# Layernorm apply and the expansion of the inverse row sums moved from the Vector engine to GpSimd in the batch pipeline

A Trainium2 kernel in raw Bass, reviewed for correctness before it was run.

## The reference

~~~python
import numpy as np
import jax
import jax.numpy as jnp
def _softmax(x, axis=-1):
    return jax.nn.softmax(x, axis=axis)
def _gelu(x):
    return jax.nn.gelu(x, approximate=True)
def _silu(x):
    return jax.nn.silu(x)
def _sigmoid(x):
    return jax.nn.sigmoid(x)
def _layernorm(x, axis=-1, eps=1e-05):
    m = jnp.mean(x, axis=axis, keepdims=True)
    v = jnp.var(x, axis=axis, keepdims=True)
    return (x - m) / jnp.sqrt(v + eps)
def _scatter_add(tgt, idx, src, axis=0):
    return tgt.at[idx].add(src)
def _segment_sum(src, seg, n):
    return jax.ops.segment_sum(src, seg, n)
kernel_name = 'mk_xattn_ffn_d1_seqx_r4_185b08'
def setup_inputs(seed: int=0):
    np.random.seed(seed)
    _w = jnp.asarray
    def _rec_inputs():
        import jax
        import jax.numpy as jnp
        _rk = jax.random.key(seed)
        x = -0.0002928 + 1 * jax.random.normal(jax.random.fold_in(_rk, 1), (8, 512, 256), jnp.float32)
        _lenS = 512 - jax.random.randint(jax.random.fold_in(_rk, 7), (8,), 0, max(1, 512 // 4) + 1, jnp.int32)
        _lenS2 = 512 - jax.random.randint(jax.random.fold_in(_rk, 8), (8,), 0, max(1, 512 // 4) + 1, jnp.int32)
        _ctx_1024P = jax.random.normal(jax.random.fold_in(_rk, 11), (8, 16, 256), jnp.float32)
        _ctx_1024c = jax.random.dirichlet(jax.random.fold_in(_rk, 511), 0.3 * jnp.ones((16,), jnp.float32), (8, 512))
        _ctx_1024t = jnp.einsum('bsk,bkd->bsd', _ctx_1024c, _ctx_1024P)
        _ctx_1024t = _ctx_1024t * jax.lax.rsqrt(jnp.mean(jnp.square(_ctx_1024t)) + 1e-12) * 0.953939
        ctx_1024 = -1.39393e-06 + 0.999914 * (_ctx_1024t + 0.3 * jax.random.normal(jax.random.fold_in(_rk, 611), (8, 512, 256), jnp.float32))
        fside_1xSxS2_0 = 0.000675642 + 1.00031 * jax.random.normal(jax.random.fold_in(_rk, 12), (1, 512, 512), jnp.float32)
        _validS = jnp.arange(512)[None, :] < _lenS[:, None]
        _validS2 = jnp.arange(512)[None, :] < _lenS2[:, None]
        _causal = jnp.tril(jnp.ones((512, 512), dtype=bool))
        mask_BxS2_bk0 = jnp.logical_not(jnp.broadcast_to(_validS2[:, :], (8, 512)))
        return (x, ctx_1024, fside_1xSxS2_0, mask_BxS2_bk0)
    x, ctx_1024, fside_1xSxS2_0, mask_BxS2_bk0 = _rec_inputs()
    def _L0_xattn_setup():
        import jax, jax.numpy as jnp
        import numpy as np
        EMBED_DIM = 256
        NUM_HEADS = 16
        HEAD_DIM = EMBED_DIM // NUM_HEADS
        SCALING = float(HEAD_DIM * 1.0) ** (-0.5)
        NEG_INF = float(np.finfo(np.float32).min)
        key = jax.random.key(seed)
        ks = jax.random.split(key, 8)
        B, T, S, E = (2, 512, 512, EMBED_DIM)
        return {'query': jax.random.normal(ks[0], (B, T, E), jnp.float32), 'key': jax.random.normal(ks[1], (B, S, E), jnp.float32), 'value': jax.random.normal(ks[2], (B, S, E), jnp.float32), 'attn_bias': jax.random.normal(ks[3], (1, T, S), jnp.float32), 'key_padding_mask': jax.random.randint(ks[4], (B, S), 0, 2).astype(bool), 'in_proj_w': jax.random.normal(ks[5], (3 * E, E), jnp.float32) * E ** (-0.5), 'in_proj_b': jnp.zeros((3 * E,), jnp.float32), 'out_proj_w': jax.random.normal(ks[6], (E, E), jnp.float32) * E ** (-0.5), 'out_proj_b': jnp.zeros((E,), jnp.float32)}
    _L0_xattn_all = _L0_xattn_setup()
    _L0_xattn_in = {k: v for k, v in _L0_xattn_all.items() if k in ('in_proj_w', 'in_proj_b', 'out_proj_w', 'out_proj_b')}
    del _L0_xattn_all
    def _L0_ffn_setup():
        import jax, jax.numpy as jnp
        import numpy as np
        BLOCK = 16
        _GRID = jnp.array([0.0, 0.5, 1.0, 1.5, 2.0, 3.0, 4.0, 6.0], dtype=jnp.float32)
        _MID = jnp.array([0.25, 0.75, 1.25, 1.75, 2.5, 3.5, 5.0], dtype=jnp.float32)
        def fp4_quant_dequant(x):
            shape = x.shape
            xb = x.reshape(shape[:-1] + (shape[-1] // BLOCK, BLOCK))
            scale = jnp.max(jnp.abs(xb), axis=-1, keepdims=True) / 6.0
            scale = jnp.maximum(scale, jnp.float32(1e-12))
            xn = xb / scale
            idx = jnp.searchsorted(_MID, jnp.abs(xn))
            q = _GRID[idx] * jnp.sign(xn) * scale
            return q.reshape(shape)
        def fp4_linear(x, w):
            xq = fp4_quant_dequant(x)
            wq = fp4_quant_dequant(w)
            return jnp.einsum('bsk,nk->bsn', xq, wq)
        key = jax.random.key(seed)
        k1, k2, k3, k4 = jax.random.split(key, 4)
        H, I = (256, 704)
        x = jax.random.normal(k1, (4, 1024, H), dtype=jnp.float32)
        w_gate = jax.random.normal(k2, (I, H), dtype=jnp.float32) * 0.02
        w_up = jax.random.normal(k3, (I, H), dtype=jnp.float32) * 0.02
        w_down = jax.random.normal(k4, (H, I), dtype=jnp.float32) * 0.02
        return {'x': x, 'w_gate': w_gate, 'w_up': w_up, 'w_down': w_down}
    _L0_ffn_all = _L0_ffn_setup()
    _L0_ffn_in = {k: v for k, v in _L0_ffn_all.items() if k in ('w_gate', 'w_up', 'w_down')}
    del _L0_ffn_all
    return {'x': x, 'ctx_1024': ctx_1024, 'fside_1xSxS2_0': fside_1xSxS2_0, 'mask_BxS2_bk0': mask_BxS2_bk0, 'L0_xattn_in_proj_w': _L0_xattn_in['in_proj_w'], 'L0_xattn_in_proj_b': _L0_xattn_in['in_proj_b'], 'L0_xattn_out_proj_w': _L0_xattn_in['out_proj_w'], 'L0_xattn_out_proj_b': _L0_xattn_in['out_proj_b'], 'L0_ffn_w_gate': _L0_ffn_in['w_gate'], 'L0_ffn_w_up': _L0_ffn_in['w_up'], 'L0_ffn_w_down': _L0_ffn_in['w_down']}
def reference(x, ctx_1024, fside_1xSxS2_0, mask_BxS2_bk0, L0_xattn_in_proj_w, L0_xattn_in_proj_b, L0_xattn_out_proj_w, L0_xattn_out_proj_b, L0_ffn_w_gate, L0_ffn_w_up, L0_ffn_w_down):
    import jax
    import jax.numpy as jnp
    def _L0_xattn_ref(query, key, value, attn_bias, key_padding_mask, in_proj_w, in_proj_b, out_proj_w, out_proj_b):
        import jax, jax.numpy as jnp
        import numpy as np
        EMBED_DIM = 256
        NUM_HEADS = 16
        HEAD_DIM = EMBED_DIM // NUM_HEADS
        SCALING = float(HEAD_DIM * 1.0) ** (-0.5)
        NEG_INF = float(np.finfo(np.float32).min)
        B, T, E = query.shape
        S = key.shape[1]
        H, D = (NUM_HEADS, HEAD_DIM)
        w_q, w_k, w_v = (in_proj_w[:E], in_proj_w[E:2 * E], in_proj_w[2 * E:])
        b_q, b_k, b_v = (in_proj_b[:E], in_proj_b[E:2 * E], in_proj_b[2 * E:])
        q = (query @ w_q.T + b_q).reshape(B, T, H, D)
        k = (key @ w_k.T + b_k).reshape(B, S, H, D)
        v = (value @ w_v.T + b_v).reshape(B, S, H, D)
        scores = jnp.einsum('bthd,bshd->bhts', q * SCALING, k)
        scores = scores + attn_bias[None]
        scores = jnp.where(key_padding_mask[:, None, None, :], NEG_INF, scores)
        attn = jax.nn.softmax(scores, axis=-1)
        out = jnp.einsum('bhts,bshd->bthd', attn, v).reshape(B, T, E)
        return out @ out_proj_w.T + out_proj_b
    def _L0_ffn_ref(x, w_gate, w_up, w_down):
        import jax, jax.numpy as jnp
        import numpy as np
        BLOCK = 16
        _GRID = jnp.array([0.0, 0.5, 1.0, 1.5, 2.0, 3.0, 4.0, 6.0], dtype=jnp.float32)
        _MID = jnp.array([0.25, 0.75, 1.25, 1.75, 2.5, 3.5, 5.0], dtype=jnp.float32)
        def fp4_quant_dequant(x):
            shape = x.shape
            xb = x.reshape(shape[:-1] + (shape[-1] // BLOCK, BLOCK))
            scale = jnp.max(jnp.abs(xb), axis=-1, keepdims=True) / 6.0
            scale = jnp.maximum(scale, jnp.float32(1e-12))
            xn = xb / scale
            idx = jnp.searchsorted(_MID, jnp.abs(xn))
            q = _GRID[idx] * jnp.sign(xn) * scale
            return q.reshape(shape)
        def fp4_linear(x, w):
            xq = fp4_quant_dequant(x)
            wq = fp4_quant_dequant(w)
            return jnp.einsum('bsk,nk->bsn', xq, wq)
        gate = fp4_linear(x, w_gate)
        y = fp4_linear(x, w_up)
        h = jax.nn.silu(gate) * y
        return fp4_linear(h, w_down)
    x = x + _L0_xattn_ref(_layernorm(x, axis=-1), ctx_1024, ctx_1024, fside_1xSxS2_0, mask_BxS2_bk0, L0_xattn_in_proj_w, L0_xattn_in_proj_b, L0_xattn_out_proj_w, L0_xattn_out_proj_b)
    x = x + _L0_ffn_ref(_layernorm(x, axis=-1), L0_ffn_w_gate, L0_ffn_w_up, L0_ffn_w_down)
    return x
_drawn_inputs = setup_inputs
def setup_inputs(seed=0):
    import zlib
    import numpy as np
    out = dict(_drawn_inputs(seed))
    spreads = {'L0_xattn_in_proj_b': (0.0, 0.1), 'L0_xattn_out_proj_b': (0.0, 0.1)}
    factors = {}
    for name, (base, spread) in spreads.items():
        noise = np.random.default_rng([zlib.crc32(name.encode()), seed]).standard_normal(out[name].shape)
        drawn = base * np.exp(spread * noise) if base else spread * noise
        out[name] = jnp.asarray(drawn.astype(out[name].dtype))
    for name, factor in factors.items():
        out[name] = (out[name] * factor).astype(out[name].dtype)
    return out
~~~

## The kernel before

This version passed the check below.

Parts that the change does not touch are left out, as marked.

~~~python
from contextlib import ExitStack
import concourse.bass as bass
from concourse import mybir
P = 128
F32 = mybir.dt.float32
F32R = mybir.dt.float32r
U32 = mybir.dt.uint32
U8 = mybir.dt.uint8
ALU = mybir.AluOpType
ACT = mybir.ActivationFunctionType
AX = mybir.AxisListType
H, D = 16, 16
BLOCK = 16
MASKED = -(2.0 ** 100)
BIG = 3.0e38
LN_EPS = 1e-5
MIN_SCALE = 1e-12
MAGIC = 1.5 * 2.0 ** 22
TIE_DOWN = 1.0 + 2.0 ** -22
def xattn_ffn(nc, x, ctx, bias, mask, w_in, b_in, w_out, b_out, w_gate, w_up, w_down, out):
    B, S, E = x.shape
    I = w_gate.shape[0]
    NT = S // P
    EC = E // P
    SC = S // P
    TILES = 32
    UNIT = 8
    ROWS = B * NT
    IC = -(-I // P)
    ILAST = I - (IC - 1) * P
    NXB, NHB = E // BLOCK, I // BLOCK
    SCALE = float(D) ** -0.5
# ... lines 33 to 38 left out
    with cx:
        def sb(name, shape, dt=F32):
            return cx.enter_context(nc.sbuf_tensor(name, shape, dt))
        def sem(name):
            return cx.enter_context(nc.semaphore(name))
# ... lines 44 to 63 left out
        RING = 8
# ... lines 65 to 67 left out
        mask_neg = cut(S)
        xn = cut(NT, E)
        xnT = cut(EC, S)
        ctx_n = cut(NT, E)
# ... lines 72 to 76 left out
        row_sum = cut(EC, NT * 8)
        inv_sum = cut(NT * 8)
        inv_exp = cut(NT, 8, D)
        inv_T = cut(S)
        w_inT = cut(EC, 3 * E)
# ... lines 82 to 90 left out
        stats = sb("stats", [P, NT, 6])
        mean_var = sb("mean_var", [P, NT, 2])
        var_eps = sb("var_eps", [P, NT])
        rstd = sb("rstd", [P, NT])
        stats2 = sb("stats2", [P, 2, 6])
        mean_var_b = sb("mean_var_b", [P, NT, 2])
# ... lines 97 to 105 left out
        GU = 2 * I
        w_guT = cut(EC, GU)
        w_dnT = cut(IC, E)
        QW = 2 * IC * E + 2 * I
# ... lines 110 to 134 left out
        psum = cx.enter_context(nc.psum_tensor("psum", [P, 8, 512], F32))
        ps_score, ps_T, ps_O, ps_misc = psum[:, 0:3, :], psum[:, 3:6, :], psum[:, 6, :], psum[:, 7, :]
        PV_AT = (0, 2, 4, 5)
        T_LAG = 5
        TAKE_LAG = 5
# ... lines 140 to 154 left out
        pv_ready = sem("pv_ready")
        tp_ready, tp_taken = sem("tp_ready"), sem("tp_taken")
        q_ready, q_taken = sem("q_ready"), sem("q_taken")
        k_ready, k_taken = sem("k_ready"), sem("k_taken")
        v_ready, v_taken = sem("v_ready"), sem("v_taken")
        r_ready, r_taken = sem("r_ready"), sem("r_taken")
        o_ready, o_taken = sem("o_ready"), sem("o_taken")
        q_high, q_low = sem("q_high"), sem("q_low")
# ... lines 163 to 165 left out
        maskneg_ready = sem("maskneg_ready")
        stats_step, meanvar_ready = sem("stats_step"), sem("meanvar_ready")
        vareps_step, rstd_ready = sem("vareps_step"), sem("rstd_ready")
        xn_ready = sem("xn_ready")
        xbo_ready = sem("xbo_ready")
        inv_step, inv_ready = sem("inv_step"), sem("inv_ready")
        oT_ready = sem("oT_ready")
        stats2_step, meanvar2_ready = sem("stats2_step"), sem("meanvar2_ready")
# ... lines 174 to 192 left out
        def batches(eng, body):
# ... lines 194 to 196 left out
            body(B - 1)
        def plain(eng):
            eng.sem_inc(waited, 1)
        def is_first(b):
            return isinstance(b, int) and b == 0
        def is_last(b):
            return isinstance(b, int) and b == B - 1
        def tile_of(j):
            u, jj = j // UNIT, j % UNIT
            return u, u // 2, u % 2, (u // 2) * 2 + jj // 4, jj % 4
        def bank_of(j):
            j = j % TILES
# ... lines 209 to 220 left out
        def live(m):
            return not isinstance(m, int) or 0 <= m < ROWS
        def one(m):
            return bass.ds(m, 1)
        @block.sync
        def _(sp):
            sp.dma_start(w_nat[:, 0:6, :], w_in.rearrange("(c p) e -> p c e", p=P)).then_inc(w_in_sem, 16)
            sp.dma_start(w_nat[:, 6:8, :], w_out.rearrange("(c p) e -> p c e", p=P)).then_inc(w_in_sem, 16)
            sp.dma_start(x1[:, 0:NT, :], x_v[:, 0:NT, :]).then_inc(x0_in, 16)
            sp.dma_start(ctx_n[:, :, :], ctx_v[:, 0]).then_inc(ctx_in, 16)
            with nc.allow_non_contiguous_dma(reason="biases, 4 bytes a row"):
                sp.dma_start(b_qk[:, :], b_in[0:2 * E].rearrange("(c p) -> p c", p=P)).then_inc(small_in, 16)
            sp.dma_start(bv_bc, b_in[2 * E:3 * E].rearrange("(o e) -> o e", o=1).to_broadcast([P, E])).then_inc(small_in, 16)
            sp.dma_start(bo_bc, b_out.rearrange("(o e) -> o e", o=1).to_broadcast([P, E])).then_inc(small_in, 16)
            sp.dma_start(mask_u8[:, :], mask[0:1, :].to_broadcast([P, S])).then_inc(mask_in, 16)
            for h in range(2):
                sp.dma_start(bias_m[:, 2 * h:2 * h + 2, :], bias_v[:, 2 * h:2 * h + 2, :]).then_inc(bias_in[h], 16)
            sp.dma_start(x1[:, NT:ROWS, :], x_v[:, NT:ROWS, :]).then_inc(xrest_in, 16)
            def stack(n_oct, o, n_tiles_free):
                wait(sp, q_low, n_oct)
                plain(sp)
                wait(sp, score_ready, n_tiles_free)
                plain(sp)
                for j in range(4):
                    rows = slice(32 * j, 32 * j + 32)
# ... lines 246 to 248 left out
                wait(sp, k_low, n_oct)
                plain(sp)
                for j in range(4):
                    rows = slice(32 * j, 32 * j + 32)
# ... lines 253 to 256 left out
            def body(b):
                if not is_last(b):
                    nb = b + 1
                    wait(sp, tp_ready, 4 * b + 4)
                    plain(sp)
                    sp.dma_start(ctx_n[:, :, :], ctx_v[:, one(nb)].rearrange("p o t e -> p (o t) e")).then_inc(ctx_in, 16)
                    wait(sp, maskneg_ready, b + 1)
                    plain(sp)
                    sp.dma_start(mask_u8[:, :], mask[one(nb), :].to_broadcast([P, S])).then_inc(mask_in, 16)
                stack(2 * b + 2, 1, b * 2 * TILES)
                if not is_last(b):
                    stack(2 * b + 3, 0, b * 2 * TILES + TILES)
                    for h in range(2):
                        sp.wait_ge(biased, b * 2 * TILES + TILES + (2 * h + 2) * UNIT)
                        plain(sp)
                        sp.dma_start(bias_m[:, 2 * h:2 * h + 2, :], bias_v[:, 2 * h:2 * h + 2, :]).then_inc(bias_in[h], 16)
            batches(sp, body)
# ... lines 274 to 277 left out
                    sp.wait_ge(g_pad, 1)
                sp.dma_start(w_gu_nat[:, g, 0:IC - 1, :], w[0:(IC - 1) * P, :].rearrange("(c p) e -> p c e", p=P)).then_inc(g_in, 16)
                sp.dma_start(w_gu_nat[0:ILAST, g, IC - 1, :], w[(IC - 1) * P:I, :]).then_inc(g_in, 16)
            sp.dma_start(w_dn_nat[:, :, :], w_down.rearrange("(c p) n -> p c n", p=P)).then_inc(g_in, 16)
            def step(n, par):
                m = n - 4
                if live(m):
                    wait(sp, fout_ready, m + 1)
                    plain(sp)
                    sp.dma_start(out_v[:, one(m), :].rearrange("p o e -> p (o e)"), f_out[:, par, :]).then_inc(stored[par], 16)
            ffn_loop(sp, step)
            for par in range(2):
                sp.wait_ge(stored[par], 16 * (ROWS // 2))
        @block.gpsimd
        def _(pool):
            pool.memset(ident[:, :], 0.0).then_inc(const_step, 1)
            pool.memset(eps_t[:, :], LN_EPS).then_inc(const_step, 1)
            pool.memset(neg_half[:, :], -0.5).then_inc(const_step, 1)
            pool.wait_ge(const_step, 3)
            pool.affine_select(out=ident[:, :], in_=ident[:, :], compare_op=ALU.not_equal, fill=1.0,
                               base=0, pattern=[[-1, P]], channel_multiplier=1).then_inc(ident_ready, 1)
            pool.memset(vpad, 0.0).then_inc(vpad_zero, 1)
            def rstd_of(n_batch):
                pool.wait_ge(meanvar_ready, 4 * n_batch)
                pool.tensor_tensor(var_eps[:, :], mean_var[:, :, 1], eps_t[:, :], ALU.add).then_inc(vareps_step, 1)
                pool.wait_ge(vareps_step, n_batch)
                pool.tensor_tensor(rstd[:, :], var_eps[:, :], neg_half[:, :], ALU.pow).then_inc(rstd_ready, 1)
            def rstd2_of(b):
                pool.wait_ge(meanvar2_ready, 4 * (b + 1))
                pool.tensor_tensor(var_eps2[:, :], mean_var_b[:, :, 1], eps_t[:, :], ALU.add).then_inc(vareps2_step, 1)
                pool.wait_ge(vareps2_step, b + 1)
                pool.tensor_tensor(rstd2[:, bass.ds(b * NT, NT)], var_eps2[:, :], neg_half[:, :], ALU.pow).then_inc(rstd2_ready, 1)
                pool.wait_ge(rstd2_ready, b + 1)
            def add_bo(b):
                pool.wait_ge(xn_ready, 4 * (b + 1))
                rows = x1[:, bass.ds(b * NT, NT), :]
                pool.tensor_tensor(rows, rows, bo_bc.unsqueeze(1).to_broadcast([P, NT, E]), ALU.add).then_inc(xbo_ready, 1)
            def lows(n_oct):
                pool.wait_ge(q_high, n_oct)
                pool.tensor_tensor(ql[:, :, :], q32, qh[:, :, :].bitcast(F32), ALU.subtract).then_inc(q_low, 1)
                pool.wait_ge(k_high, n_oct)
                pool.tensor_tensor(kl[:, :], k32, kh[:, :].bitcast(F32), ALU.subtract).then_inc(k_low, 1)
            def bias_of(b):
                pool.wait_ge(maskneg_ready, b + 1)
                for tt in range(NT):
                    pool.wait_ge(bias_in[tt // 2], 16 * (b + 1))
                    pool.tensor_tensor(bias_m[:, tt, :], bias_m[:, tt, :], mask_neg, ALU.add).then_inc(bias_ready, 1)
            rstd_of(1)
            bias_of(0)
            lows(1)
            pool.wait_ge(small_in, 48)
            add_bo(0)
            def body(b):
                lows(2 * b + 2)
                if not is_last(b):
                    rstd_of(b + 2)
                    add_bo(b + 1)
                if not is_first(b):
                    rstd2_of(b - 1)
                if not is_last(b):
                    lows(2 * b + 3)
                    bias_of(b + 1)
            batches(pool, body)
            pool.wait_ge(oT_ready, 2 * B)
            pool.wait_ge(o_ready, 2 * B)
            for g in range(2):
                last = pool.memset(w_gu_nat[:, g, IC - 1, :], 0.0)
            last.then_inc(g_pad, 1)
            rstd2_of(B - 1)
            def fp4_round(y, t, ready, n_ready, done, n_step):
                pool.wait_ge(ready, n_ready)
                plain(pool)
                pool.tensor_scalar(t, t, 1.0, MAGIC, ALU.max, ALU.mult).then_inc(p_step, 1)
                pool.wait_ge(p_step, n_step + 1)
                pool.tensor_tensor(y, y, t, ALU.add).then_inc(p_step, 1)
                pool.wait_ge(p_step, n_step + 2)
                return pool.tensor_tensor(y, y, t, ALU.subtract).then_inc(done, 1)
            fp4_round(wq, wt, gw_y, 1, gw_q, 0)
            pool.wait_ge(gw_q, 1)
            pool.tensor_tensor(wq.rearrange("p (n k) -> p n k", k=BLOCK), wq.rearrange("p (n k) -> p n k", k=BLOCK),
                               w_s.unsqueeze(2).to_broadcast([P, QW // BLOCK, BLOCK]), ALU.mult).then_inc(gw_q, 1)
            base = 2
            def step(n, par):
                def steps(m_x, m_h):
                    mx = min(max(m_x, 0), ROWS) if isinstance(m_x, int) else m_x
                    mh = min(max(m_h, 0), ROWS) if isinstance(m_h, int) else m_h
                    return mx * 3 + mh * 2 + base
                m = n - 1
                if live(m):
                    fp4_round(f_hy[:, 1 - par, :], f_ht[:, 1 - par, :], fhy_ready, m + 1, fhr_ready, steps(n + 2, n - 1))
                m = n + 2
                if live(m):
# ... lines 370 to 373 left out
                    pool.tensor_tensor(f_xq[:, par, :].rearrange("p (n k) -> p n k", k=BLOCK), y.rearrange("p (n k) -> p n k", k=BLOCK),
                                       f_xs[:, par, :].unsqueeze(2).to_broadcast([P, NXB, BLOCK]), ALU.mult).then_inc(fxq_ready, 1)
            ffn_loop(pool, step)
        @block.scalar
        def _(act):
            def maskneg(b):
                act.wait_ge(mask_in, 16 * (b + 1))
                wait(act, bias_ready, 4 * b)
                act.activation(mask_neg, mask_u8[:, :], ACT.Copy, scale=MASKED).then_inc(maskneg_ready, 1)
            def take_T(bp, i):
                act.wait_ge(tp_ready, 4 * bp + i + 1)
                dst = (xnT, ctxT)[i // 2][:, i % 2, :]
                act.activation(dst, psum[:, 4 + i, :] if is_first(bp) else ps_misc, ACT.Copy).then_inc(tp_taken, 1)
            def take_q(n, o, parities=(0, 1)):
                act.wait_ge(q_ready, n + 1)
# ... lines 389 to 406 left out
            def period(b, o):
                first, last = is_first(b), is_last(b)
                n = 2 * b + o
                t0 = n * TILES
                for j in range(TILES):
                    u, half, r, tt, k = tile_of(j)
                    jj = j % UNIT
                    slot = j % RING
                    act.wait_ge(biased, t0 + j + 1)
                    act.activation(prob[:, slot, :], prob[:, slot, :], ACT.Exp, bias=neg_max[:, slot:slot + 1], scale=-1.0,
                                   accum_out=row_sum[:, o, tt * 8 + 2 * k + r:tt * 8 + 2 * k + r + 1]).then_inc(exp_ready, 1)
                    take_prob(b, o, j - TAKE_LAG, t0 + j - TAKE_LAG)
                    if (u, jj) in ((0, 3), (0, 4)) and (o == 0 or not last):
                        take_q(n + 1, 1 - o, [jj - 3])
                    if (u, jj) == (0, 7) and (o == 0 or not last):
                        take_k(n + 1, 1 - o)
                    if (u, jj) == (1, 1) and not (first and o == 0):
                        take_r(n - 1)
                    if o == 0 and not last:
                        if (u, jj) in ((2, 1), (2, 7), (3, 1), (3, 3)):
                            take_T(b + 1, ((2, 1), (2, 7), (3, 1), (3, 3)).index((u, jj)))
                    if o == 1 and not last and (u, jj) == (1, 5):
                        maskneg(b + 1)
            def take_prob(b, o, j, i):
                if j % 2 == 0 or (isinstance(i, int) and i < 0):
                    return
                jm = j % TILES
                u, half, r, tt, k = tile_of(jm)
                act.wait_ge(T_ready, i + 1)
                units = (i - jm % UNIT) // UNIT if isinstance(i, int) else (2 * b + o) * 4 + (j - jm) // UNIT + u
                wait(act, pv_ready, units - 1)
                act.activation(probT[:, u % 2, k, :, (tt % 2) * P:(tt % 2) * P + P],
                               ps_T[:, bank_of(jm)[0], :].rearrange("p (c t) -> p c t", c=SC), ACT.Copy).then_inc(T_odd, 1)
            def take_r(n):
                act.wait_ge(r_ready, n + 1)
                wait(act, oT_ready, n)
                act.activation(inv_T, ps_misc, ACT.Copy).then_inc(r_taken, 1)
# ... lines 444 to 460 left out
                    act.wait_ge(fxT_ready, m + 1)
                    wait(act, fgu_ready, m - 1)
                    act.activation(f_xqT[:, 1 - par, :, :].rearrange("p c t -> p (c t)"), ps_x[:, 0:E], ACT.Copy).then_inc(fxT_taken, 1)
                m = n - 3
                if live(m):
                    act.wait_ge(fhT_ready, m + 1)
                    wait(act, fdn_ready, m - 1)
                    act.activation(f_hqT[:, 1 - par, 0:IC - 1, :].rearrange("p c t -> p (c t)"), ps_h[:, 0:(IC - 1) * P], ACT.Copy)
                    act.activation(f_hqT[0:ILAST, 1 - par, IC - 1, :], ps_h[0:ILAST, (IC - 1) * P:IC * P], ACT.Copy).then_inc(fhT_taken, 1)
                m = n
                if live(m):
                    act.wait_ge(fgu_ready, m + 1)
                    wait(act, fh_ready, m - 1)
                    act.activation(f_sil[:, par, :], ps_gu[:, 0:I], ACT.Silu).then_inc(fsil_ready, 1)
            ffn_loop(act, step)
        @block.vector
        def _(dve):
            def layernorm_stats(bp, tiles=(0, 1, 2, 3)):
                for tt in tiles:
                    dve.bn_stats(stats[:, tt, :], x1[:, one(bp * NT + tt), :].rearrange("p o e -> p (o e)")).then_inc(stats_step, 1)
                if NT - 1 not in tiles:
                    return
                wait(dve, rstd_ready, bp)
                for tt in range(NT):
                    dve.wait_ge(stats_step, bp * NT + tt + 1)
                    plain(dve)
                    dve.bn_aggr(mean_var[:, tt, :], stats[:, tt, :]).then_inc(meanvar_ready, 1)
            def layernorm_apply(bp):
                dve.wait_ge(rstd_ready, bp + 1)
                dve.wait_ge(meanvar_ready, 4 * bp + 4)
                wait(dve, tp_ready, 4 * bp)
                for tt in range(NT):
                    dve.tensor_scalar(xn[:, tt, :], x1[:, one(bp * NT + tt), :].rearrange("p o e -> p (o e)"), mean_var[:, tt, 0:1],
                                      rstd[:, tt:tt + 1], ALU.subtract, ALU.mult).then_inc(xn_ready, 1)
            def high_q(n, o_prev, n_stacked):
                dve.wait_ge(q_taken, n + 1)
                wait(dve, stacked[o_prev], n_stacked)
                dve.tensor_copy(qh[:, :, :], q32).then_inc(q_high, 1)
            def high_k(n):
                dve.wait_ge(k_taken, n + 1)
                dve.tensor_copy(kh[:, :], k32).then_inc(k_high, 1)
            def take_v(n, o, heads=(0, 1)):
                dve.wait_ge(v_ready, n + 1)
                wait(dve, pv_ready, 4 * (n - 1))
                src = ps_misc.rearrange("p (c k r d) -> p r c k d", c=SC, r=2, d=D)
                bv = bv_bc[:, o * P:(o + 1) * P].rearrange("p (k r d) -> p r k d", r=2, d=D)
                dst = vpad[:, o].rearrange("p c (k r) m -> p r c k m", r=2)
                for r in heads:
                    last = dve.tensor_tensor(dst[:, r, :, :, r * D:(r + 1) * D], src[:, r],
                                             bv[:, r].unsqueeze(1).to_broadcast([P, SC, 4, D]), ALU.add)
                if 1 in heads:
                    last.then_inc(v_taken, 1)
            def inverse_sums(n, o):
                dve.wait_ge(exp_ready, (n + 1) * TILES)
                dve.reciprocal(inv_sum, row_sum[:, o, :]).then_inc(inv_step, 1)
                dve.wait_ge(inv_step, n + 1)
                wait(dve, r_ready, n)
                dve.tensor_copy(inv_exp.rearrange("p t h d -> p (t h) d"),
                                inv_sum.unsqueeze(2).to_broadcast([P, NT * 8, D])).then_inc(inv_ready, 1)
            def normalise(n, o):
                dve.wait_ge(r_taken, n + 1)
                dve.wait_ge(pv_ready, 4 * (n + 1))
                dve.tensor_tensor(oT[:, o, :], ps_O, inv_T, ALU.mult).then_inc(oT_ready, 1)
            def take_out(b, i, src):
                dve.wait_ge(o_ready, 2 * b + i + 1)
                dve.wait_ge(xbo_ready, b + 1)
                rows = x1[:, bass.ds(b * NT + 2 * i, 2), :].rearrange("p t e -> p (t e)")
                dve.tensor_tensor(rows, src, rows, ALU.add).then_inc(o_taken, 1)
            def out_stats(b, i):
                dve.wait_ge(o_taken, 2 * b + i + 1)
                plain(dve)
                for s in range(2):
                    dve.bn_stats(stats2[:, s, :], x1[:, one(b * NT + 2 * i + s), :].rearrange("p o e -> p (o e)")).then_inc(stats2_step, 1)
                for s in range(2):
                    dve.wait_ge(stats2_step, 4 * b + 2 * i + s + 1)
                    plain(dve)
                    dve.bn_aggr(mean_var_b[:, 2 * i + s, :], stats2[:, s, :]).then_inc(meanvar2_ready, 1)
                if i == 1:
                    dve.wait_ge(meanvar2_ready, 4 * (b + 1))
                    dve.tensor_copy(mean_var2[:, bass.ds(b * NT, NT), :], mean_var_b[:, :, :]).then_inc(mv2_copied, 1)
            def take_prob(b, o, j, i):
                if j % 2 == 1 or (isinstance(i, int) and i < 0):
                    return
                jm = j % TILES
                u, half, r, tt, k = tile_of(jm)
                dve.wait_ge(T_ready, i + 1)
                units = (i - jm % UNIT) // UNIT if isinstance(i, int) else (2 * b + o) * 4 + (j - jm) // UNIT + u
                wait(dve, pv_ready, units - 1)
                dve.tensor_copy(probT[:, u % 2, k, :, (tt % 2) * P:(tt % 2) * P + P],
                                ps_T[:, bank_of(jm)[0], :].rearrange("p (c t) -> p c t", c=SC)).then_inc(T_even, 1)
            dve.wait_ge(ident_ready, 1)
            for r in range(2):
                dve.tensor_reduce(parity[:, r:r + 1], ident.rearrange("p (k r d) -> p r k d", r=2, d=D)[:, r], op=ALU.add,
                                  axis=AX.XY).then_inc(parity_ready, 1)
            dve.wait_ge(parity_ready, 2)
            dve.tensor_scalar(parity4[:, :], parity[:, :], SCALE, None, ALU.mult).then_inc(parity_ready, 1)
            dve.wait_ge(small_in, 48)
            dve.wait_ge(parity_ready, 3)
            for o in range(EC):
                last = dve.tensor_scalar(b_q4[:, o, :], parity4[:, :], b_qk[:, o:o + 1], None, ALU.mult)
            last.then_inc(bq_ready, 1)
            dve.wait_ge(x0_in, 16)
            layernorm_stats(0)
            dve.wait_ge(wT_ready, 1)
            dve.tensor_copy(w_inT.rearrange("p c e -> p (c e)"), psum[:, 0:3, :].rearrange("p b n -> p (b n)")).then_inc(wT_taken, 1)
            layernorm_apply(0)
            high_q(0, 0, 0)
            high_k(0)
            dve.wait_ge(vpad_zero, 1)
            take_v(0, 0)
            dve.wait_ge(xrest_in, 16)
            def period(b, o):
                first, last = is_first(b), is_last(b)
                n = 2 * b + o
                t0 = n * TILES
                for j in range(TILES):
                    u, half, r, tt, k = tile_of(j)
                    jj = j % UNIT
                    slot = j % RING
                    dve.wait_ge(score_ready, t0 + j + 1)
                    dve.wait_ge(bias_ready, 4 * b + tt + 1)
                    wait(dve, T_ready, t0 + j - RING + 1)
                    plain(dve)
                    dve.tensor_tensor_reduce(out=prob[:, slot, :], in0=ps_score[:, bank_of(j)[0], :], in1=bias_m[:, tt, :], scale=-1.0,
                                             scalar=BIG, op0=ALU.add, op1=ALU.min,
                                             accum_out=neg_max[:, slot:slot + 1]).then_inc(biased, 1)
                    take_prob(b, o, j - TAKE_LAG, t0 + j - TAKE_LAG)
                    if (u, jj) == (0, 5) and (o == 0 or not last):
                        high_q(n + 1, o, 512 * (b + 1))
                    if (u, jj) == (1, 0) and (o == 0 or not last):
                        high_k(n + 1)
                    if (u, jj) == (0, 4) and not (first and o == 0):
                        inverse_sums(n - 1, 1 - o)
                    if (u, jj) == (1, 4) and not (first and o == 0):
                        normalise(n - 1, 1 - o)
                    if (u, jj) in ((1, 6), (1, 7)) and (o == 0 or not last):
                        take_v(n + 1, 1 - o, [jj - 6])
                    if o == 0 and not last:
                        if (u, jj) in ((0, 0), (0, 1), (0, 2), (0, 3)):
                            layernorm_stats(b + 1, [jj])
                        if (u, jj) == (1, 1):
                            layernorm_apply(b + 1)
                    if o == 1 and (u, jj) == (0, 2):
                        wait(dve, rstd2_ready, b)
                    if o == 0 and not first and (u, jj) in ((2, 5), (3, 7)):
                        take_out(b - 1, u - 2, ps_misc)
                    if ((o, u, jj) == (0, 2, 7) and not first) or ((o, u, jj) == (1, 0, 1) and not first):
                        out_stats(b - 1, 0 if o == 0 else 1)
            def body(b):
                period(b, 0)
                period(b, 1)
            batches(dve, body)
            for j in range(TAKE_LAG):
                take_prob(B, 0, j - TAKE_LAG, 2 * B * TILES + j - TAKE_LAG)
            inverse_sums(2 * B - 1, 1)
            normalise(2 * B - 1, 1)
            for i in range(2):
                take_out(B - 1, i, ps_score[:, i, :])
                out_stats(B - 1, i)
            count = [0]
            def link(ins):
                ins.then_inc(f_step, 1)
                count[0] = count[0] + 1
                dve.wait_ge(f_step, count[0])
            def blocks(a):
                return a.rearrange("p (n k) -> p n k", k=BLOCK)
            def fp4_scale(v, y, t, am, sr, s):
                nb = am.shape[-1]
                link(dve.tensor_reduce(am, blocks(v), op=ALU.max, axis=AX.X, apply_absolute_value=True))
                dve.tensor_scalar(s, am, 1.0 / 6.0, MIN_SCALE, ALU.mult, ALU.max)
                link(dve.tensor_scalar(sr, am, TIE_DOWN / 6.0, MIN_SCALE, ALU.mult, ALU.max))
                link(dve.reciprocal(sr, sr))
                link(dve.tensor_tensor(blocks(y), blocks(v), sr.unsqueeze(2).to_broadcast([P, nb, BLOCK]), ALU.mult))
                return dve.tensor_scalar(t.bitcast(U32), y.bitcast(U32), 0x7F800000, None, ALU.bitwise_and)
            dve.wait_ge(g_in, 16 * 5)
            fp4_scale(wq, wq, wt, w_am, w_r, w_s).then_inc(gw_y, 1)
            weights_steps = count[0]
            X_STEPS, H_STEPS = 5, 4
            def step(n, par):
# ... lines 640 to 643 left out
                if live(m):
                    dve.wait_ge(fsil_ready, m + 1)
                    wait(dve, fhy_ready, m)
                    ins = dve.tensor_tensor(f_h, f_sil[:, 1 - par, :], ps_gu[:, I:2 * I], ALU.mult)
                    ins.then_inc(fh_ready, 1)
                    dve.wait_ge(fh_ready, m + 1)
# ... lines 650 to 652 left out
                if live(m):
# ... lines 654 to 656 left out
                    dve.tensor_tensor(blocks(f_hq[:, par, :]), blocks(f_hy[:, par, :]),
                                      f_hs[:, par, :].unsqueeze(2).to_broadcast([P, nb, BLOCK]), ALU.mult).then_inc(fhq_ready, 1)
                m = n - 4
                if live(m):
                    dve.wait_ge(fdn_ready, m + 1)
                    if not (isinstance(m, int) and m < 2):
                        dve.wait_ge(stored[par], 8 * (m - par))
                    dve.tensor_tensor(f_out[:, par, :], ps_y[:, par, 0:E], x1[:, one(m), :].rearrange("p o e -> p (o e)"),
                                      ALU.add).then_inc(fout_ready, 1)
                m = n + 2
                if live(m):
# ... lines 668 to 672 left out
                    dve.wait_ge(f_step, count[0])
                    link(dve.tensor_scalar(f_xn, x1[:, one(m), :].rearrange("p o e -> p (o e)"),
                                           mean_var2[:, one(m), 0:1].rearrange("p o e -> p (o e)"), rstd2[:, one(m)], ALU.subtract, ALU.mult))
                    wait(dve, fxq_ready, m - 1)
                    fp4_scale(f_xn, f_xy[:, par, :], f_xt[:, par, :], f_xam, f_xsr, f_xs[:, par, :]).then_inc(fy_ready, 1)
            ffn_loop(dve, step)
        @block.tensor
        def _(pe):
            def transposes(out_, in_):
                return pe.transpose(out_, in_, ident[:, :])
            def make_T(bp, i, bank):
                if i < 2:
                    pe.wait_ge(xn_ready, 4 * bp + 4)
                else:
                    pe.wait_ge(ctx_in, 16 * (bp + 1))
                src = (xn, ctx_n)[i // 2]
                for tt in range(NT):
                    last = transposes(bank[:, tt * P:(tt + 1) * P], src[:, tt, (i % 2) * P:(i % 2 + 1) * P])
                last.then_inc(tp_ready, 1)
            def make_q(o, chunks=(0, 1)):
                for c in chunks:
# ... lines 694 to 708 left out
            def make_r(n):
                pe.wait_ge(inv_ready, n + 1)
                for tt in range(NT):
                    last = transposes(ps_misc[:, tt * P:(tt + 1) * P], inv_exp[:, tt].rearrange("p h d -> p (h d)"))
                last.then_inc(r_ready, 1)
            def make_out(b, i, bank, parts=(0, 1)):
                pe.wait_ge(oT_ready, 2 * b + 2)
                for s in parts:
                    tt = 2 * i + s
                    for c in range(EC):
                        last = pe.matmul(bank[:, s * E:(s + 1) * E], oT[:, c, tt * P:(tt + 1) * P], w_outT[:, c, :],
                                         start=c == 0, stop=c == EC - 1)
                if 1 in parts:
# ... lines 722 to 763 left out
            def period(b, o):
                first, last = is_first(b), is_last(b)
                n = 2 * b + o
                place["period"] = n
                t0 = n * TILES
                pe.wait_ge(stacked[o], 512 * (b + 1))
                for j in range(TILES):
                    u, half, r, tt, k = tile_of(j)
                    jj = j % UNIT
                    bank, back = bank_of(j)
                    wait(pe, biased, t0 + j - back + 1)
                    pe.matmul(ps_score[:, bank, :], q_stack[o][:, k, r, tt * P:(tt + 1) * P], k_stack[o][:, k, :],
                              start=True, stop=True).then_inc(score_ready, 1)
                    transpose_prob(j - T_LAG, t0 + j - T_LAG)
                    c = PV_AT.index(jj) if jj in PV_AT else None
                    if c is not None and not (first and o == 0 and u < 2):
                        pu, po = (u - 2) % 4, o if u >= 2 else 1 - o
                        units = 4 * n + u - 2
# ... lines 782 to 784 left out
                        values(po, pu, c, units)
                    at = (u, jj)
                    if o == 0 or not last:
                        if at == (0, 1):
                            if o == 0:
                                pe.wait_ge(v_taken, n + 1)
                            elif not first:
                                pe.wait_ge(o_taken, 2 * b)
                            pe.wait_ge(tp_taken, 4 * b + 4 if o == 0 else 4 * b + 8)
# ... lines 794 to 805 left out
                        if at == (1, 6):
                            make_v(1 - o, [2, 3])
                    if at == (1, 1) and not (first and o == 0):
                        if o == 0 or not last:
                            pe.wait_ge(k_taken, n + 2)
                        else:
                            pe.wait_ge(o_taken, 2 * b)
                        make_r(n - 1)
                    if o == 0 and not last:
                        if at == (2, 1):
                            pe.wait_ge(v_taken, n + 2)
# ... lines 817 to 824 left out
                        if at == (3, 4):
                            pe.wait_ge(tp_taken, 4 * b + 7)
                            make_T(b + 1, 3, ps_misc)
                    if o == 0 and not first:
                        if at == (2, 3):
                            pe.wait_ge(v_taken, n + 2)
                            if not last:
                                pe.wait_ge(tp_taken, 4 * b + 5)
                            make_out(b - 1, 0, ps_misc, [0])
# ... lines 834 to 918 left out
_INS = ['x', 'ctx_1024', 'fside_1xSxS2_0', 'mask_BxS2_bk0', 'L0_xattn_in_proj_w', 'L0_xattn_in_proj_b',
        'L0_xattn_out_proj_w', 'L0_xattn_out_proj_b', 'L0_ffn_w_gate', 'L0_ffn_w_up', 'L0_ffn_w_down']
def kernel(**inputs):
# ... lines 922 to 927 left out
    for name in _INS:
        a = _np.ascontiguousarray(inputs[name])
        arrays[f"in_{name}_dram"] = a
        args.append(nc.dram_tensor(f"in_{name}_dram", a.shape, _mybir.dt.from_np(a.dtype), kind="ExternalInput").ap())
    shape = inputs['x'].shape
    args.append(nc.dram_tensor("out_0_dram", shape, _mybir.dt.float32, kind="ExternalOutput").ap())
# ... lines 934 to 937 left out
~~~

## The change

The change takes two elementwise jobs off the busy Vector queue and gives them to GpSimd. `layernorm_apply` now runs on Pool after the `rstd` it needs. `inverse_sums` keeps only the reciprocal on DVE, while a new `expand_inverse` broadcasts `inv_sum` into `inv_exp` for the PE transpose. Pool's batch body is reordered so that each new job follows its inputs, and DVE gains a wait on `inv_ready` before it overwrites `inv_sum`.

~~~diff
--- before.py
+++ after.py
@@ -301,8 +301,20 @@
                 pool.wait_ge(meanvar_ready, 4 * n_batch)
                 pool.tensor_tensor(var_eps[:, :], mean_var[:, :, 1], eps_t[:, :], ALU.add).then_inc(vareps_step, 1)
                 pool.wait_ge(vareps_step, n_batch)
                 pool.tensor_tensor(rstd[:, :], var_eps[:, :], neg_half[:, :], ALU.pow).then_inc(rstd_ready, 1)
+            def layernorm_apply(bp):
+                pool.wait_ge(rstd_ready, bp + 1)
+                wait(pool, tp_ready, 4 * bp)
+                plain(pool)
+                for tt in range(NT):
+                    pool.tensor_scalar(xn[:, tt, :], x1[:, one(bp * NT + tt), :].rearrange("p o e -> p (o e)"), mean_var[:, tt, 0:1],
+                                       rstd[:, tt:tt + 1], ALU.subtract, ALU.mult).then_inc(xn_ready, 1)
+            def expand_inverse(n):
+                pool.wait_ge(inv_step, n + 1)
+                wait(pool, r_ready, n)
+                pool.tensor_scalar(inv_exp.rearrange("p t h d -> p (t h) d"), inv_sum.unsqueeze(2).to_broadcast([P, NT * 8, D]),
+                                   1.0, None, ALU.mult).then_inc(inv_ready, 1)
             def rstd2_of(b):
                 pool.wait_ge(meanvar2_ready, 4 * (b + 1))
                 pool.tensor_tensor(var_eps2[:, :], mean_var_b[:, :, 1], eps_t[:, :], ALU.add).then_inc(vareps2_step, 1)
                 pool.wait_ge(vareps2_step, b + 1)
@@ -322,23 +334,30 @@
                 for tt in range(NT):
                     pool.wait_ge(bias_in[tt // 2], 16 * (b + 1))
                     pool.tensor_tensor(bias_m[:, tt, :], bias_m[:, tt, :], mask_neg, ALU.add).then_inc(bias_ready, 1)
             rstd_of(1)
+            layernorm_apply(0)
             bias_of(0)
             lows(1)
             pool.wait_ge(small_in, 48)
             add_bo(0)
             def body(b):
+                if not is_first(b):
+                    expand_inverse(2 * b - 1)
+                if not is_last(b):
+                    rstd_of(b + 2)
                 lows(2 * b + 2)
                 if not is_last(b):
-                    rstd_of(b + 2)
+                    layernorm_apply(b + 1)
                     add_bo(b + 1)
+                expand_inverse(2 * b)
                 if not is_first(b):
                     rstd2_of(b - 1)
                 if not is_last(b):
                     lows(2 * b + 3)
                     bias_of(b + 1)
             batches(pool, body)
+            expand_inverse(2 * B - 1)
             pool.wait_ge(oT_ready, 2 * B)
             pool.wait_ge(o_ready, 2 * B)
             for g in range(2):
                 last = pool.memset(w_gu_nat[:, g, IC - 1, :], 0.0)
@@ -484,15 +503,8 @@
                 for tt in range(NT):
                     dve.wait_ge(stats_step, bp * NT + tt + 1)
                     plain(dve)
                     dve.bn_aggr(mean_var[:, tt, :], stats[:, tt, :]).then_inc(meanvar_ready, 1)
-            def layernorm_apply(bp):
-                dve.wait_ge(rstd_ready, bp + 1)
-                dve.wait_ge(meanvar_ready, 4 * bp + 4)
-                wait(dve, tp_ready, 4 * bp)
-                for tt in range(NT):
-                    dve.tensor_scalar(xn[:, tt, :], x1[:, one(bp * NT + tt), :].rearrange("p o e -> p (o e)"), mean_var[:, tt, 0:1],
-                                      rstd[:, tt:tt + 1], ALU.subtract, ALU.mult).then_inc(xn_ready, 1)
             def high_q(n, o_prev, n_stacked):
                 dve.wait_ge(q_taken, n + 1)
                 wait(dve, stacked[o_prev], n_stacked)
                 dve.tensor_copy(qh[:, :, :], q32).then_inc(q_high, 1)
@@ -511,13 +523,10 @@
                 if 1 in heads:
                     last.then_inc(v_taken, 1)
             def inverse_sums(n, o):
                 dve.wait_ge(exp_ready, (n + 1) * TILES)
+                wait(dve, inv_ready, n)
                 dve.reciprocal(inv_sum, row_sum[:, o, :]).then_inc(inv_step, 1)
-                dve.wait_ge(inv_step, n + 1)
-                wait(dve, r_ready, n)
-                dve.tensor_copy(inv_exp.rearrange("p t h d -> p (t h) d"),
-                                inv_sum.unsqueeze(2).to_broadcast([P, NT * 8, D])).then_inc(inv_ready, 1)
             def normalise(n, o):
                 dve.wait_ge(r_taken, n + 1)
                 dve.wait_ge(pv_ready, 4 * (n + 1))
                 dve.tensor_tensor(oT[:, o, :], ps_O, inv_T, ALU.mult).then_inc(oT_ready, 1)
@@ -562,9 +571,8 @@
             dve.wait_ge(x0_in, 16)
             layernorm_stats(0)
             dve.wait_ge(wT_ready, 1)
             dve.tensor_copy(w_inT.rearrange("p c e -> p (c e)"), psum[:, 0:3, :].rearrange("p b n -> p (b n)")).then_inc(wT_taken, 1)
-            layernorm_apply(0)
             high_q(0, 0, 0)
             high_k(0)
             dve.wait_ge(vpad_zero, 1)
             take_v(0, 0)
@@ -597,10 +605,8 @@
                         take_v(n + 1, 1 - o, [jj - 6])
                     if o == 0 and not last:
                         if (u, jj) in ((0, 0), (0, 1), (0, 2), (0, 3)):
                             layernorm_stats(b + 1, [jj])
-                        if (u, jj) == (1, 1):
-                            layernorm_apply(b + 1)
                     if o == 1 and (u, jj) == (0, 2):
                         wait(dve, rstd2_ready, b)
                     if o == 0 and not first and (u, jj) in ((2, 5), (3, 7)):
                         take_out(b - 1, u - 2, ps_misc)
~~~

## The check

The check is the build for the chip, then a run in the instruction-level simulator with its race detector on. The run must end, and the outputs must be finite and agree with the reference within bounds. The ways it can end:

A. it passes
B. a data race: two accesses to the same memory (SBUF, PSUM or DRAM) that nothing orders, a PSUM bank conflict among them
C. a semaphore race: a wait that different increments can meet, or an increment or clear that is not ordered with a wait and can change what the wait sees
D. deadlock or hang: instructions wait on each other for ever, whether the build finds the cycle, the simulator stops, or the run times out
E. NaN or inf turns up in an output or on the way
F. wrong values: finite, but they differ from the reference by more than the check allows
G. a read of memory that was never written or still holds another tile's data, or an access out of bounds
H. the build refuses the kernel: no space, an operand or instruction that the hardware rules do not allow, or a check of the builder such as low-precision accumulation
I. the chip stops the program with an error

## The review, before the run

**Buffers that changed engine**

- `xn`: Pool writes it after `wait(pool, tp_ready, 4 * bp)`, so the previous batch's four transposes are done. PE reads it after `xn_ready` reaches 4·bp+4. Safe.
- `rstd`: Pool writes and reads it, with `pool.wait_ge(rstd_ready, bp + 1)` between. The next write comes after `add_bo` has waited on `xn_ready`. Safe.
- `mean_var`: Pool now reads it after `rstd_ready`, while DVE's `bn_aggr` waits only for `rstd_ready >= bp`. The gap is closed transitively. `layernorm_stats(b + 1)` runs in `period(b, 0)` behind `score_ready`, and those scores need q, `xnT` and all four `xn_ready` of batch b. Safe.
- `x1`: Pool's reads follow DVE's statistics through `meanvar_ready`, and DVE has waited on `x0_in` or `xrest_in`. `add_bo` waits on `xn_ready` before it overwrites the rows. Safe.
- `inv_sum`: DVE writes after `wait(dve, inv_ready, n)`, and Pool reads after `inv_step >= n + 1`. Safe.
- `inv_exp`: Pool writes after `r_ready >= n`, and PE reads after `inv_ready >= n + 1`. Safe.

**Totals**

`xn_ready` still rises by 4 per batch. `inv_step` and `inv_ready` each rise by 1 per period. Pool calls `expand_inverse` for every n from 0 to 2B−1 exactly once. No wait exceeds its final total, so only the order remains to be checked.

**Order between the Pool and DVE queues**

Pool's body(b) is now `expand_inverse(2b-1)`, `rstd_of(b+2)`, `lows(2b+2)`, `layernorm_apply(b+1)`, `add_bo(b+1)`, `expand_inverse(2b)`, `rstd2_of(b-1)`, `lows(2b+3)`, `bias_of(b+1)`.

For b = 0:
- `rstd_of(2)` needs DVE's j = 3, and `lows(2)` needs (0,5) and (1,0). Both are reachable.
- `expand_inverse(0)` needs `inv_step >= 1`, which DVE raises in `period(0, 1)` at (0,4).
- DVE gets there because `bias_of(0)` and `lows(2)` are done and `wait(dve, rstd2_ready, 0)` asks for nothing.
- `lows(3)` and `bias_of(1)` follow. This trip works.

For b = 1:
- `expand_inverse(1)` needs `inv_step >= 2`, raised in `period(1, 0)` at (0,4). It is met.
- `rstd_of(3)`, `lows(4)`, `layernorm_apply(2)` and `add_bo(2)` are all met during `period(1, 0)`.
- `expand_inverse(2)` then blocks on `pool.wait_ge(inv_step, n + 1)`, that is `inv_step >= 3`. The third increment is `inverse_sums(2, 0)`, which DVE issues in `period(1, 1)` at `(u, jj) == (0, 4)`.
- Two tiles earlier in that period, DVE executes `if o == 1 and (u, jj) == (0, 2): wait(dve, rstd2_ready, b)`, which needs `rstd2_ready >= 1`.
- The only source of that first increment is `rstd2_of(0)`. In Pool's body(1) it now stands after `expand_inverse(2)`.

So DVE at j = 2 waits for Pool's `rstd2_of(0)`, and Pool waits for DVE's j = 4. `inv_step` stays at 2 and `rstd2_ready` at 0. Each queue runs in program order, so neither can pass its wait. ACT, PE and SP then stop on `biased`, `score_ready` and their successors.

In the old version nothing ahead of `rstd2_of(b - 1)` in Pool's body depended on `period(b, 1)`, so the same DVE wait was harmless. Placing `rstd2_of(b - 1)` before `expand_inverse(2 * b)` would break the cycle.

**Other doubts**

`expand_inverse` issues a Pool `tensor_scalar` directly after waits whose values come from the loop variable. `fp4_round` and the new `layernorm_apply` both put `plain(pool)` in that position. If that form cannot carry such a wait, the build could refuse the kernel first. DVE's `tensor_scalar` did without `plain`, so this is a smaller risk.

Numerics are unchanged: the same subtract and multiply, and a multiply by 1.0 in place of a copy. Neither moved operation touches PSUM, which GpSimd cannot access.

The least trusted place is `expand_inverse(2 * b)` ahead of `rstd2_of(b - 1)`.

A 3%, B 3%, C 1%, D 87%, E 0.5%, F 1%, G 0.5%, H 3.5%, I 0.5%

Forecast: D

## The result

The version deadlocked.

~~~text
DeadlockException: Deadlock detected!
simulate(): machine quiescent with 31 timeline(s) still parked — deadlock:
  core 0 I-1372: parked on DeviceAcquire { device: Engine { engine: Activation, component: WAIT_STAGE }, role: OTHER, parts: DeviceParts { mask: 65535, mode: 0 } }
  core 0 I-1372: parked on SemWait { wait: SyncWait { sync_type: semaphore, id: 117, ant_name: Some("biased"), wait_mode: sem_ge_reg, wait_value: None, wait_reg: Some("Activation_tmp_1369") }, receive_overhead_ns: 8 }
  core 0 I-1374: parked on DeviceAcquire { device: Engine { engine: Activation, component: WAIT_STAGE }, role: OTHER, parts: DeviceParts { mask: 65535, mode: 0 } }
  core 0 I-257: parked on SemWait { wait: SyncWait { sync_type: semaphore, id: 136, ant_name: Some("q_low"), wait_mode: sem_ge_reg, wait_value: None, wait_reg: Some("SP_tmp_254") }, receive_overhead_ns: 0 }
  core 0 I-2915: parked on SemWait { wait: SyncWait { sync_type: semaphore, id: 156, ant_name: Some("rstd2_ready"), wait_mode: sem_ge_reg, wait_value: None, wait_reg: Some("DVE_DVE_batches_fori_2406_i_snap_2409") }, receive_overhead_ns: 11 }
  core 0 I-549: parked on SemWait { wait: SyncWait { sync_type: semaphore, id: 149, ant_name: Some("inv_step"), wait_mode: sem_ge_reg, wait_value: None, wait_reg: Some("Pool_tmp_546") }, receive_overhead_ns: 8 }
  core 0 I-5529: parked on DeviceAcquire { device: Engine { engine: PE, component: WAIT_STAGE }, role: OTHER, parts: DeviceParts { mask: 65535, mode: 0 } }
  core 0 I-5529: parked on SemWait { wait: SyncWait { sync_type: semaphore, id: 120, ant_name: Some("T_even"), wait_mode: sem_ge_reg, wait_value: None, wait_reg: Some("PE_tmp_5446") }, receive_overhead_ns: 29 }
  core 0 I-5530: parked on DeviceAcquire { device: Engine { engine: PE, component: WAIT_STAGE }, role: OTHER, parts: DeviceParts { mask: 65535, mode: 0 } }
  core 0 I-5531: parked on DeviceAcquire { device: Engine { engine: PE, component: WAIT_STAGE }, role: OTHER, parts: DeviceParts { mask: 65535, mode: 0 } }
  core 0 I-5532: parked on DeviceAcquire { device: Engine { engine: PE, component: WAIT_STAGE }, role: OTHER, parts: DeviceParts { mask: 65535, mode: 0 } }
  core 0 I-5533: parked on DeviceAcquire { device: Engine { engine: PE, component: WAIT_STAGE }, role: OTHER, parts: DeviceParts { mask: 65535, mode: 0 } }
  core 0 I-5534: parked on DeviceAcquire { device: Engine { engine: PE, component: WAIT_STAGE }, role: OTHER, parts: DeviceParts { mask: 65535, mode: 0 } }
[cut]
~~~

## The repair

A later version passed the same check. Against the failing version:

~~~diff
--- before.py
+++ after.py
@@ -296,28 +296,22 @@
             pool.wait_ge(const_step, 3)
             pool.affine_select(out=ident[:, :], in_=ident[:, :], compare_op=ALU.not_equal, fill=1.0,
                                base=0, pattern=[[-1, P]], channel_multiplier=1).then_inc(ident_ready, 1)
             pool.memset(vpad, 0.0).then_inc(vpad_zero, 1)
             def rstd_of(n_batch):
                 pool.wait_ge(meanvar_ready, 4 * n_batch)
                 pool.tensor_tensor(var_eps[:, :], mean_var[:, :, 1], eps_t[:, :], ALU.add).then_inc(vareps_step, 1)
                 pool.wait_ge(vareps_step, n_batch)
                 pool.tensor_tensor(rstd[:, :], var_eps[:, :], neg_half[:, :], ALU.pow).then_inc(rstd_ready, 1)
-            def layernorm_apply(bp):
-                pool.wait_ge(rstd_ready, bp + 1)
-                wait(pool, tp_ready, 4 * bp)
-                plain(pool)
-                for tt in range(NT):
-                    pool.tensor_scalar(xn[:, tt, :], x1[:, one(bp * NT + tt), :].rearrange("p o e -> p (o e)"), mean_var[:, tt, 0:1],
-                                       rstd[:, tt:tt + 1], ALU.subtract, ALU.mult).then_inc(xn_ready, 1)
             def expand_inverse(n):
                 pool.wait_ge(inv_step, n + 1)
                 wait(pool, r_ready, n)
+                plain(pool)
                 pool.tensor_scalar(inv_exp.rearrange("p t h d -> p (t h) d"), inv_sum.unsqueeze(2).to_broadcast([P, NT * 8, D]),
                                    1.0, None, ALU.mult).then_inc(inv_ready, 1)
             def rstd2_of(b):
                 pool.wait_ge(meanvar2_ready, 4 * (b + 1))
                 pool.tensor_tensor(var_eps2[:, :], mean_var_b[:, :, 1], eps_t[:, :], ALU.add).then_inc(vareps2_step, 1)
                 pool.wait_ge(vareps2_step, b + 1)
                 pool.tensor_tensor(rstd2[:, bass.ds(b * NT, NT)], var_eps2[:, :], neg_half[:, :], ALU.pow).then_inc(rstd2_ready, 1)
                 pool.wait_ge(rstd2_ready, b + 1)
             def add_bo(b):
@@ -329,35 +323,33 @@
                 pool.tensor_tensor(ql[:, :, :], q32, qh[:, :, :].bitcast(F32), ALU.subtract).then_inc(q_low, 1)
                 pool.wait_ge(k_high, n_oct)
                 pool.tensor_tensor(kl[:, :], k32, kh[:, :].bitcast(F32), ALU.subtract).then_inc(k_low, 1)
             def bias_of(b):
                 pool.wait_ge(maskneg_ready, b + 1)
                 for tt in range(NT):
                     pool.wait_ge(bias_in[tt // 2], 16 * (b + 1))
                     pool.tensor_tensor(bias_m[:, tt, :], bias_m[:, tt, :], mask_neg, ALU.add).then_inc(bias_ready, 1)
             rstd_of(1)
-            layernorm_apply(0)
             bias_of(0)
             lows(1)
             pool.wait_ge(small_in, 48)
             add_bo(0)
             def body(b):
                 if not is_first(b):
                     expand_inverse(2 * b - 1)
                 if not is_last(b):
                     rstd_of(b + 2)
                 lows(2 * b + 2)
                 if not is_last(b):
-                    layernorm_apply(b + 1)
                     add_bo(b + 1)
-                expand_inverse(2 * b)
                 if not is_first(b):
                     rstd2_of(b - 1)
+                expand_inverse(2 * b)
                 if not is_last(b):
                     lows(2 * b + 3)
                     bias_of(b + 1)
             batches(pool, body)
             expand_inverse(2 * B - 1)
             pool.wait_ge(oT_ready, 2 * B)
             pool.wait_ge(o_ready, 2 * B)
             for g in range(2):
                 last = pool.memset(w_gu_nat[:, g, IC - 1, :], 0.0)
@@ -498,18 +490,25 @@
                 for tt in tiles:
                     dve.bn_stats(stats[:, tt, :], x1[:, one(bp * NT + tt), :].rearrange("p o e -> p (o e)")).then_inc(stats_step, 1)
                 if NT - 1 not in tiles:
                     return
                 wait(dve, rstd_ready, bp)
                 for tt in range(NT):
                     dve.wait_ge(stats_step, bp * NT + tt + 1)
                     plain(dve)
                     dve.bn_aggr(mean_var[:, tt, :], stats[:, tt, :]).then_inc(meanvar_ready, 1)
+            def layernorm_apply(bp, tiles=(0, 1, 2, 3)):
+                dve.wait_ge(rstd_ready, bp + 1)
+                dve.wait_ge(meanvar_ready, 4 * bp + 4)
+                wait(dve, tp_ready, 4 * bp)
+                for tt in tiles:
+                    dve.tensor_scalar(xn[:, tt, :], x1[:, one(bp * NT + tt), :].rearrange("p o e -> p (o e)"), mean_var[:, tt, 0:1],
+                                      rstd[:, tt:tt + 1], ALU.subtract, ALU.mult).then_inc(xn_ready, 1)
             def high_q(n, o_prev, n_stacked):
                 dve.wait_ge(q_taken, n + 1)
                 wait(dve, stacked[o_prev], n_stacked)
                 dve.tensor_copy(qh[:, :, :], q32).then_inc(q_high, 1)
             def high_k(n):
                 dve.wait_ge(k_taken, n + 1)
                 dve.tensor_copy(kh[:, :], k32).then_inc(k_high, 1)
             def take_v(n, o, heads=(0, 1)):
                 dve.wait_ge(v_ready, n + 1)
@@ -566,18 +565,19 @@
             dve.wait_ge(small_in, 48)
             dve.wait_ge(parity_ready, 3)
             for o in range(EC):
                 last = dve.tensor_scalar(b_q4[:, o, :], parity4[:, :], b_qk[:, o:o + 1], None, ALU.mult)
             last.then_inc(bq_ready, 1)
             dve.wait_ge(x0_in, 16)
             layernorm_stats(0)
             dve.wait_ge(wT_ready, 1)
             dve.tensor_copy(w_inT.rearrange("p c e -> p (c e)"), psum[:, 0:3, :].rearrange("p b n -> p (b n)")).then_inc(wT_taken, 1)
+            layernorm_apply(0)
             high_q(0, 0, 0)
             high_k(0)
             dve.wait_ge(vpad_zero, 1)
             take_v(0, 0)
             dve.wait_ge(xrest_in, 16)
             def period(b, o):
                 first, last = is_first(b), is_last(b)
                 n = 2 * b + o
                 t0 = n * TILES
@@ -600,19 +600,21 @@
                     if (u, jj) == (0, 4) and not (first and o == 0):
                         inverse_sums(n - 1, 1 - o)
                     if (u, jj) == (1, 4) and not (first and o == 0):
                         normalise(n - 1, 1 - o)
                     if (u, jj) in ((1, 6), (1, 7)) and (o == 0 or not last):
                         take_v(n + 1, 1 - o, [jj - 6])
                     if o == 0 and not last:
                         if (u, jj) in ((0, 0), (0, 1), (0, 2), (0, 3)):
                             layernorm_stats(b + 1, [jj])
-                    if o == 1 and (u, jj) == (0, 2):
+                        if (u, jj) in ((1, 2), (1, 5)):
+                            layernorm_apply(b + 1, (0, 1) if jj == 2 else (2, 3))
+                    if o == 1 and (u, jj) == (3, 0):
                         wait(dve, rstd2_ready, b)
                     if o == 0 and not first and (u, jj) in ((2, 5), (3, 7)):
                         take_out(b - 1, u - 2, ps_misc)
                     if ((o, u, jj) == (0, 2, 7) and not first) or ((o, u, jj) == (1, 0, 1) and not first):
                         out_stats(b - 1, 0 if o == 0 else 1)
             def body(b):
                 period(b, 0)
                 period(b, 1)
             batches(dve, body)
~~~

## Which parts matter

Each of these was run through the same check:

- the repair without its part at lines 305 to 311 (from `def layernorm_apply(bp):`) of the failing version: passed the check
- the repair without its part at lines 315 to 315 (from `pool.tensor_scalar(inv_exp.rearrange("p t h d -> p (t h) d"), inv_sum.`) of the failing version: passed the check
- only the part of the repair at lines 315 to 315 (from `pool.tensor_scalar(inv_exp.rearrange("p t h d -> p (t h) d"), inv_sum.`) of the failing version: deadlocked, as before
- only the part of the repair at lines 338 to 338 (from `layernorm_apply(0)`) of the failing version: deadlocked, as before
- only the part of the repair at lines 350 to 355 (from `layernorm_apply(b + 1)`) of the failing version: deadlocked, as before
- only the part of the repair at lines 507 to 507 (from `def high_q(n, o_prev, n_stacked):`) of the failing version: deadlocked, as before

## Why

The fault is where the new call stands in Pool's batch body:

```
                expand_inverse(2 * b)
                if not is_first(b):
                    rstd2_of(b - 1)
```

**Code order on each queue**

- Pool: `pool.wait_ge(inv_step, n + 1)` with n = 2b comes first. The increment of `rstd2_ready` inside `rstd2_of(b - 1)` comes after it.
- DVE, in `period(b, 1)`: `wait(dve, rstd2_ready, b)` stands at `(u, jj) == (0, 2)`, tile j = 2. `inverse_sums(2b, 0)`, which raises `inv_step` to 2b+1, stands at (0, 4), tile j = 4.

Each queue thus waits ahead of the increment the other needs. Pool needs `inv_step` at 2b+1, held behind DVE's j = 2. DVE needs `rstd2_ready` at b, held behind Pool's wait. For b = 0 there is no `rstd2_of` and DVE needs zero, so that trip passes. For b = 1, `inv_step` stays at 2 against 3 and `rstd2_ready` at 0 against 1.

In the old version DVE waited on its own `inv_step`, and Pool did not wait on it at all.

**The tool's message**

DVE is parked on `rstd2_ready` with a loop-variable register, and Pool is parked on `inv_step`. A DVE already at that wait has issued `inv_step` up to 2b, so Pool's pending wait must be that of `expand_inverse(2 * b)`. The others are downstream:

- SP's `q_low` fits `lows(2 * b + 3)`, which stands later on Pool.
- ACT's `biased` and PE's `T_even` come from DVE.

Register values are not printed. That b = 1 is the trip comes from counting.

**The repair**

Two edits bear on the cycle:

- Pool now runs `rstd2_of(b - 1)` before `expand_inverse(2 * b)`. Its input `meanvar2_ready >= 4 * b` comes from `out_stats(b - 1, 1)` at j = 1 of `period(b, 1)`, ahead of either DVE wait.
- DVE's wait moves from (0, 2) to (3, 0), behind `inverse_sums`. It still precedes the next overwrite of `mean_var_b`, at (2, 7) of the following batch or, for the last batch, after the loop.

By reading, either edit alone breaks the cycle. Both change real order, so this is a cure and not a silenced check. Neither was run alone.

**Unrelated or unproven parts**

- `plain(pool)` in `expand_inverse`: the repair without it passed, and it alone still deadlocked.
- Deleting Pool's definition of `layernorm_apply`: the repair without that deletion passed.
- The DVE definition alone still deadlocked, since nothing called it.
- The part at 350 to 355 alone deadlocked although it holds the Pool swap. It also drops Pool's `layernorm_apply(b + 1)` with no DVE call in its place. `xn_ready` then stays at 4 while `add_bo(1)` waits for 8. That run therefore does not test the swap.
- The part at 338 alone removes the only writer of `xn` for batch 0, so it stops for a similar reason.

The evidence does not settle whether the layernorm move had to be undone. By reading it makes no cycle. The failing version with only the two Pool calls swapped is one small candidate repair (not run).

## On a chip

The fault would hang a chip too, since Pool and DVE each run their own instruction stream and would wait on semaphores that only the other could raise. The Trainium skill's "Debugging Trainium Hangs" lists an unsatisfiable set of semaphore waits as a cause of kernel hangs, ending in a timeout or status 1204. No chip run is shown.

## The review in hindsight

The review forecast D and named the pair the tool reports. The deciding step was to write Pool's new body out in order for b = 1 and set it against DVE's tile order: `inv_step >= 3` comes from j = 4, while DVE stops at j = 2 for a count that stands later on Pool. The totals had already balanced, and the review did not stop there.

One detail was loose. It put SP behind `biased`, `score_ready` and their successors, whereas SP was parked on `q_low`, which Pool's `lows` raises.

It also kept a small doubt over the missing `plain(pool)` in `expand_inverse`. The failing version was built and simulated without it, and the repair without that line passed, so the doubt is closed.

Its suggested swap of `rstd2_of(b - 1)` and `expand_inverse(2 * b)` is in the repair but was never run by itself. It also did not mention that moving DVE's wait past (0, 4) would break the cycle by the same reasoning.

## What to carry to other kernels

When work moves to another in-order engine, it can bring a new wait on the engine left behind onto that queue, and everything after the wait then depends on that engine. For each new wait, list the increments that stand behind it and check that the other engine does not wait for one of them, directly or through a third engine, before it raises what is awaited. Balanced totals do not show this. Trace a middle trip, since the first trip here skipped one side of the cycle.
